# A change to a kernel

A Trainium2 kernel in raw Bass. Each change is traced through the code before it is run; then its result is given, and at the end why.

## The inputs

The reference program's inputs, by name, type and shape:

~~~text
x: float32 [1354, 128]
adj: float32 [1354, 1354]
L0_gnn_W: float32 [128, 128]
L0_gnn_B: float32 [128]
L0_ffn_Wg: float32 [128, 8]
L0_ffn_bg: float32 [8]
L0_ffn_bias: float32 [8]
L0_ffn_W1: float32 [8, 128, 256]
L0_ffn_b1: float32 [8, 256]
L0_ffn_W2: float32 [8, 256, 128]
L0_ffn_b2: float32 [8, 128]
L1_gnn_gat_W: float32 [3, 128, 128]
L1_gnn_gat_a: float32 [3, 256, 1]
L1_gnn_edge_Wih: float32 [384, 128]
L1_gnn_edge_Whh: float32 [384, 128]
L1_gnn_edge_bih: float32 [384]
L1_gnn_edge_bhh: float32 [384]
L1_gnn_node_Wih: float32 [384, 128]
L1_gnn_node_Whh: float32 [384, 128]
L1_gnn_node_bih: float32 [384]
L1_gnn_node_bhh: float32 [384]
L1_ffn_router_w: float32 [8, 128]
L1_ffn_w1: float32 [8, 341, 128]
L1_ffn_w2: float32 [8, 128, 341]
L1_ffn_w3: float32 [8, 341, 128]
~~~

## The kernel

This version passes the check below. Parts that the changes do not touch are left out, as marked.

~~~python
from contextlib import ExitStack
import concourse.bass as bass
from concourse import mybir
F32 = mybir.dt.float32
F32R = mybir.dt.float32r
BF16 = mybir.dt.bfloat16
I32 = mybir.dt.int32
ALU = mybir.AluOpType
ACT = mybir.ActivationFunctionType
AX = mybir.AxisListType
P = 128
N = 1354
T = -(-N // P)
NP = T * P
CW = 512
C = -(-N // CW)
E = 8
H0 = 256
M0 = H0 // P
H1 = 341
M1 = -(-H1 // P)
K = 3
NONE = 1.0e30
SIGN = -(1 << 31)
PARTS = 3
def rows(t):
    return min(P, N - t * P)
def width(c):
    return min(CW, N - c * CW)
def cols(c):
    return slice(c * CW, c * CW + width(c))
def tiles(c):
    return range(c * CW // P, min(T, (c + 1) * CW // P))
# ... lines 34 to 38 left out
RING1 = 5
PIECES = C * T
def beside(c, i):
# ... lines 42 to 67 left out
    return plan.get(i, [])
LN_ORDER = [(0, c) for c in range(C)] + [(1, 0)]
# ... lines 70 to 75 stand in the diff
    with ExitStack() as ctx:
        def sb(name, shape, dt=F32):
# ... lines 78 to 90 stand in the diff
                        used += n
                assert used <= bytes_, (slot, used, bytes_)
            sb(slot, [P, bytes_ // 4])
            return out
        xT = sb("xT", [P, N])
        zT = sb("zT", [P, NP])
        gruw = sb("gruw", [P, 2, 3 * P])
        hTok = sb("hTok", [P, T, P])
        regL = sb("regL", [P, 6 * CW])
        regR = sb("regR", [P, 1030])
        ident = sb("ident", [P, P])
        sel6 = sb("sel6", [P, 6])
# ... lines 103 to 111 left out
        gru_c = sb("gru_c", [P, 2, 4])
# ... lines 113 to 115 left out
        dcol = sb("dcol", [P, T])
# ... lines 117 to 121 left out
        g16 = sb("g16", [P, 4, 16], F32R)
        rs = sb("rs", [P, 2, 4])
# ... lines 124 to 147 stand in the diff
            [("hW", [P, T, K * P], F32)],
        ])
        (w_ring, masks, eplus) = place("slotE", N * 4, [
            [("w_ring", [P, 2, CW], F32)],
            [("masks", [P, 2, N], BF16)],
            [("eplus", [P, N], F32)],
        ])
        xc_ring = regL[:, 0:2 * CW].rearrange("p (r n) -> p r n", r=2)
# ... lines 156 to 163 stand in the diff
        rank = regR[:, 0:2 * 4 * E * E].rearrange("p (i n) -> p i n", i=2)
        u = regR[:, 512:512 + T * 6].rearrange("p (t j) -> p t j", t=T)
        ur = regR[:, 580:580 + T * 6].rearrange("p (t j) -> p t j", t=T)
        S = [S_a[:, 0, :], S_a[:, 1, :], hTok[:, :, :].rearrange("p t n -> p (t n)")]
        bk = [ctx.enter_context(nc.psum_tensor(f"bank{i}", [P, CW], F32)) for i in range(8)]
        B_SIDE = bk[0]
        B_GNN, B_Y0 = bk[2], bk[3]
        B_GATE = [bk[4], bk[1]]
        B_H = bk[5:8]
        B_MSG = [bk[1], bk[3], bk[4]]
# ... lines 174 to 185 stand in the diff
            x1_ready x2_ready x3_ready x4_ready
# ... lines 187 to 202 stand in the diff
                full = (T - 1) * P
                sp.dma_start(adjT[:, 0:T - 1, cols(c)],
                             adjT_d[0:full, cols(c)].rearrange("(t p) n -> p t n", p=P)).then_inc(s[f"adjT_in{c}"], 16)
                sp.dma_start(adjT[0:N - full, T - 1, cols(c)], adjT_d[full:N, cols(c)]).then_inc(s[f"adjT_in{c}"], 16)
            sp.dma_start(xT[:, :], xT_d).then_inc(s["x_in"], 16)
            sp.dma_start(Wl0[:, :], W_d).then_inc(s["wts0_in"], 16)
            sp.dma_start(rowW[0:1, 0:P], B_d).then_inc(s["wts0_in"], 16)
            sp.dma_start(rowW[0:1, P:P + E], bg_d).then_inc(s["wts0_in"], 16)
            sp.dma_start(rowW[0:1, P + E:P + 2 * E], bias_d).then_inc(s["wts0_in"], 16)
# ... lines 212 to 223 left out
            sp.dma_start(ga[:, :], ga_d).then_inc(s["gat_in"], 16)
            for n, (bi, bh) in enumerate([(ebih_d, ebhh_d), (nbih_d, nbhh_d)]):
                sp.dma_start(gru_b[:, n, 0, :], bi).then_inc(s["gru_in"], 16)
                sp.dma_start(gru_b[:, n, 1, :], bh).then_inc(s["gru_in"], 16)
            sp.dma_start(gruw[:, 0, :], eWih_d).then_inc(s["gru_in"], 16)
            sp.dma_start(gruw[:, 1, :], eWhh_d).then_inc(s["gru_in"], 16)
            sp.wait_ge(s["x2_ready"], C)
            sp.wait_ge(s["hw_ps"], T)
            for t in range(T):
                sp.dma_start(adjR[0:rows(t), t, :], adj_d[t * P:t * P + rows(t), :]).then_inc(s[f"adjR_in{t // 4}"], 16)
# ... lines 234 to 242 stand in the diff
                sp.dma_start(w2s[0:r, :, m, :], w2_d[m * P:m * P + r, :, :]).then_inc(s["w2_in"], 16)
            sp.wait_ge(s["gat_mm"], K * C)
            sp.dma_start(rw[:, :], rw_d).then_inc(s["rw_in"], 16)
            for c in range(C):
                sp.wait_ge(s["x4_ready"], c + 1)
                sp.dma_start(out_d[:, cols(c)], xT[:, cols(c)]).then_inc(s["out_done"], 16)
            sp.wait_ge(s["out_done"], 16 * C)
        @block.gpsimd
        def _(pool):
# ... lines 252 to 274 left out
            for t in range(T):
                r = rows(t)
                blk = adjR[0:r, t, t * P:t * P + r]
                pool.wait_ge(s["dcol_set"], t + 1)
# ... lines 279 to 285 stand in the diff
        CONSTS = 2 + 2 + PARTS
        @block.scalar
        def _(act):
            def ln_square(l, c):
                n, w = LN_AT[l, c], width(c)
                at(act, "ln_xc", n + 1)
                at(act, "ln_z", n - 1)
                nc.scalar.activation(y_ring[:, n % 2, 0:w], xc_ring[:, n % 2, 0:w], ACT.Square).then_inc(s["ln_sq"], 1)
            def ln_rsqrt(l, c):
                n, w = LN_AT[l, c], width(c)
                at(act, "ln_var", n + 1)
                nc.scalar.activation(v_ring[:, n % 2, 0:w], ln_bank(l, c)[:, 0:w], ACT.Ln, bias=eps[:, 0:1]).then_inc(s["ln_log"], 1)
                at(act, "ln_log", n + 1)
                nc.scalar.activation(y_ring[:, n % 2, 0:w], v_ring[:, n % 2, 0:w], ACT.Exp, scale=-0.5).then_inc(s["ln_y0"], 1)
# ... lines 300 to 332 left out
            def router_exp(n):
                at(act, "route_d", n + 1)
                k = len(tiles(n % C)) * E
                nc.scalar.activation(rt[:, 1, 0:k], rt[:, 0, 0:k], ACT.Exp).then_inc(s["route_e"], 1)
            def side(task):
                kind = task[0]
                if kind == "sens":
                    first_reciprocal(task[1] + 2)
                    sensitivity(task[1] + 1)
                elif kind == "center":
                    ln_square(*task[1:])
                elif kind == "var":
                    ln_rsqrt(*task[1:])
                elif kind == "route":
                    router_exp(task[1])
                elif kind == "htok":
                    h_tokens(task[1])
                elif kind == "hw":
                    head_products(task[1])
# ... lines 352 to 371 left out
            for q in range(TILES0):
# ... lines 373 to 376 left out
                nc.scalar.activation(hr_ring[:, q % RING0, 0:w], B_H[q % 3][:, 0:w], ACT.Relu,
                                     bias=b1c[:, e * M0 + m:e * M0 + m + 1]).then_inc(s["h_relu"], 1)
                for task in beside(c, q % (E * M0)):
                    side(task)
            side(("center", 2, C - 1))
            side(("var", 2, C - 1))
            side(("htok", C - 1))
# ... lines 384 to 429 stand in the diff
                if g < K * T:
                    r = rows(g % T)
                    at(act, "s_set", g + 1)
                    row = S[g % 3][0:r, 0:N]
                    nc.scalar.activation(row, row, ACT.Exp, bias=lowest[0:r, g:g + 1], scale=-1.0,
                                         accum_out=den[0:r, g:g + 1]).then_inc(s["p_set"], 1)
                if g >= 2:
# ... lines 437 to 443 stand in the diff
                        if t % 4 == 0 and v == 0:
                            at(act, "gat_mm", k * C + c - 1)
                        nb = min(4, T - 4 * v)
# ... lines 447 to 474 stand in the diff
            def take_side(name, count):
                at(pe, *side_free[0])
                side_free[0] = (name, count)
# ... lines 478 to 505 left out
            def route(n):
                l, c = divmod(n, C)
                at(pe, "ln_z", LN_AT[2 * l + 1, c] + 1)
                take_side("logits_read", n + 1)
                for i, t in enumerate(tiles(c)):
                    o = B_SIDE[:, i * E:(i + 1) * E]
                    mm = nc.tensor.matmul(o, zT[:, t * P:(t + 1) * P], (Wg, rw)[l][:, :], start=True, stop=(l == 1))
                    if l == 0:
                        mm = nc.tensor.matmul(o, one[0:1, 0:1].to_broadcast([1, P]), rowW[0:1, P:P + E], start=False, stop=True)
                mm.then_inc(s["logits_ps"], 1)
                at(pe, "gates_set", n + 1)
                take_side("gt_set", n + 1)
                for i, t in enumerate(tiles(c)):
                    mm = nc.tensor.transpose(B_SIDE[0:16, i * P:(i + 1) * P], g16[:, i, :].bitcast(F32), ident[:, :])
                mm.then_inc(s["gt_ps"], 1)
            def h_tokens(c):
                at(pe, "ln_z", LN_AT[2, c] + 1)
                take_side("htok_set", c + 1)
                for i, t in enumerate(tiles(c)):
                    mm = nc.tensor.transpose(B_SIDE[:, i * P:(i + 1) * P], zT[:, t * P:(t + 1) * P], ident[:, :])
# ... lines 526 to 530 left out
            def side(task):
                kind = task[0]
                if kind == "piece":
                    piece(task[1])
                elif kind == "mean":
                    ln_mean(*task[1:])
                elif kind == "var":
                    ln_var(*task[1:])
                elif kind == "route":
                    route(task[1])
                elif kind == "htok":
                    h_tokens(task[1])
                elif kind == "hw":
                    head_products(task[1])
# ... lines 545 to 607 left out
            def neighbours(j):
# ... lines 609 to 620 left out
                for c in range(C):
                    mm = nc.tensor.matmul(B_E18[c][0:18, 0:width(c)], u18[0:r, j, 0, :], masks[0:r, j % 2, cols(c)],
# ... lines 623 to 637 left out
            nc.tensor.matmul(B_SIDE[0:1, 0:1], negtot[:, 0:1], one[:, 0:1], start=True, stop=True).then_inc(s["neg_ps"], 1)
            at(pe, "flag_set", 1)
            any_negative = pe.value_load(flag[0:1, 0:1], min_val=0, max_val=1)
            at(pe, "e18_set", C)
            with pe.If(any_negative == 1):
                for j in range(T):
                    r = rows(j)
                    at(pe, "nmask_set", j + 1)
                    for c in range(C):
                        mm = nc.tensor.matmul(B_E18[c][0:18, 0:width(c)], u18[0:r, j, 1, :], masks[0:r, j % 2, cols(c)],
# ... lines 648 to 692 stand in the diff
                    at(pe, "q_set", h + 1)
                    for v in range(3):
                        at(pe, "tr_set", 3 * (h - 1) + v + 1)
                        for i in range(min(4, T - 4 * v)):
# ... lines 697 to 727 stand in the diff
                r, w = min(P, H1 - m * P), width(c)
                first = e == 0 and m == 0
# ... lines 730 to 732 left out
                nc.tensor.matmul(B_Y1[:, 0:w], w2s[0:r, e, m, :], m1_ring[0:r, q % RING1, 0:w], start=first,
                                 stop=(e == E - 1 and m == M1 - 1)).then_inc(s["y1_mm"], 1)
            for q in range(TILES1):
                c, e, m = q // (E * M1), q // M1 % E, q % M1
                r, w = min(P, H1 - m * P), width(c)
                if m == 0:
                    at(pe, "s_gated", (q // M1 - 1) * M1)
                    nc.tensor.matmul(B_GATE[q // M1 % 2][:, 0:w], sel16[:, e:e + 1].to_broadcast([16, P]), GT1[:, c, 0:w],
                                     start=True, stop=True).then_inc(s["gate1_ps"], 1)
                    if c == 0:
                        at(pe, "w13_lo", e + 1)
# ... lines 744 to 748 left out
                exact(B_H1[q % 2][0:r, 0:w], (w13hi[:, e, 0, f], w13lo[:, e, 0, f]), x, True, True).then_inc(s["h1_ps"], 1)
                at(pe, "m_set", q - 1)
# ... lines 751 to 756 stand in the diff
        def _(dve):
            def ln_center(l, c):
# ... lines 759 to 761 left out
                nc.vector.tensor_tensor(xc_ring[:, n % 2, 0:w], xT[:, cols(c)], ln_bank(l, c)[:, 0:w], ALU.subtract).then_inc(s["ln_xc"], 1)
# ... lines 763 to 810 left out
            def link(ins):
                step[0] += 1
                ins.then_inc(s["route_step"], 1)
                dve.wait_ge(s["route_step"], step[0])
# ... lines 815 to 859 left out
                nc.vector.tensor_copy(gt, B_SIDE[0:16, 0:k * P]).then_inc(s["gt_set"], 1)
            usw = [u18[:, :, sg, :].rearrange("p t (r j) -> p t r j", r=PARTS) for sg in range(2)]
            def split_u(c):
                a, b = c * 4, c * 4 + len(tiles(c))
                at(dve, "hw_set", 2 * b)
                for part in range(PARTS):
                    src = (u if part == 0 else ur)[:, a:b, :]
                    link(nc.vector.tensor_copy(usw[0][:, a:b, part, :], src))
                    if part + 1 < PARTS:
                        link(nc.vector.tensor_tensor(ur[:, a:b, :], src, usw[0][:, a:b, part, :], ALU.subtract))
                for half in range(2):
                    nc.vector.tensor_copy(usw[1][:, a:b, :, half * K:(half + 1) * K],
                                          usw[0][:, a:b, :, (1 - half) * K:(2 - half) * K]).then_inc(s["u18_set"], 1)
            def positive(j):
                r = rows(j)
                at(dve, "mask_used", j - 1)
                at(dve, "offdiag_set", j + 1)
                if j == 0:
                    at(dve, "gnn_mm", PIECES)
                nc.vector.tensor_scalar(masks[0:r, j % 2, :], adjT[0:r, j, :], 0.0, None, ALU.is_gt).then_inc(s["mask_set"], 1)
# ... lines 880 to 900 left out
            nc.vector.tensor_copy(sel16[:, :], sel16f[:, :]).then_inc(s["sel16_set"], 1)
# ... lines 902 to 933 left out
            for q in range(TILES0):
# ... lines 935 to 939 left out
                nc.vector.tensor_tensor(hr, hr, B_GATE[q // M0 % 2][:, 0:w], ALU.mult).then_inc(s["h_gated"], 1)
                if c and q % (E * M0) == 0:
                    x2(c - 1)
                for task in beside(c, q % (E * M0)):
# ... lines 944 to 983 stand in the diff
            any_negative = dve.value_load(flag[0:1, 0:1], min_val=0, max_val=1)
            with dve.If(any_negative == 1):
                for j in range(T):
                    r = rows(j)
                    at(dve, "nmask_used", j - 1)
                    nc.vector.tensor_scalar(masks[0:r, j % 2, :], adjT[0:r, j, :], 0.0, None, ALU.is_lt).then_inc(s["nmask_set"], 1)
                for c in range(C):
# ... lines 991 to 1031 stand in the diff
                with dve.If(any_negative == 1):
                    n = 8 * g
                    for i in range(2):
# ... lines 1035 to 1045 left out
                dve.sem_inc(s["s_set"], 1)
            def attend(g):
                t = g % T
                r = rows(t)
                at(dve, "p_set", g + 1)
                nc.vector.reciprocal(rden[0:r, g:g + 1], den[0:r, g:g + 1]).then_inc(s["rden_set"], 1)
                at(dve, "rden_set", g + 1)
# ... lines 1053 to 1080 stand in the diff
                sg = s1_ring[0:r, q % 4, 0:w]
                at(dve, "gate1_ps", q // M1 + 1)
                at(dve, "s_silu", q + 1)
                nc.vector.tensor_tensor(sg, sg, B_GATE[q // M1 % 2][0:r, 0:w], ALU.mult).then_inc(s["s_gated"], 1)
                at(dve, "s_gated", q + 1)
# ... lines 1086 to 1091 stand in the diff
            at(dve, "y1_mm", TILES1)
            nc.vector.tensor_tensor(xT[:, cols(C - 1)], xT[:, cols(C - 1)], B_Y1[:, 0:width(C - 1)], ALU.add).then_inc(s["x4_ready"], 1)
def kernel(**inputs):
# ... lines 1095 to 1132 left out
    for name, a in laid.items():
        a = _np.ascontiguousarray(a)
        arrays[f"in_{name}"] = a
        args.append(nc.dram_tensor(f"in_{name}", a.shape, _mybir.dt.from_np(a.dtype), kind="ExternalInput").ap())
    args.append(nc.dram_tensor("outT", (128, 1354), _mybir.dt.float32, kind="ExternalOutput").ap())
# ... lines 1138 to 1140 left out
~~~

## The check

Each version is built for the chip and then run in the instruction-level simulator with its race detector on. The run must end, and the outputs must be finite and agree with the reference within bounds. A version can fail by a data race, a semaphore race, a deadlock, NaN or inf, wrong values, a read of memory that it has not written, or a refusal by the build. The simulator fills memory that was never written with NaN and refuses most reads of bytes that still belong to an earlier tile. The race detector takes semaphore waits and drains, with what follows from them, as order. Queue order serves between TensorE's matmuls and transposes, except in the row-tile case below; on another engine it does not order a compute instruction's write after an earlier compute instruction's read, whatever the distance. It also counts as data races, when nothing orders them, two engines on one PSUM bank and 32-partition quadrant, reads included; two matmuls from different row tiles of one tiling mode into one bank and quadrant; and two Pool instructions in which different Q7 cores both read or both write the same 16 partitions, the cores being counted from each operand's start partition. A wait on an engine's compute instruction covers its earlier compute instructions. Most reads of SBUF or PSUM bytes last written under another tensor's name are refused, padding included.

## Change 1, to the kernel above

~~~diff
--- before.py
+++ after.py
@@ -70,6 +70,32 @@
 LN_ORDER += [x[1:] for c in range(C) for i in range(E * M0) for x in beside(c, i) if x[0] == "mean"]
 LN_ORDER += [(2, C - 1)] + [(3, c) for c in range(C)]
 LN_AT = {key: n for n, key in enumerate(LN_ORDER)}
+def attention_sums():
+    steps, waiting = [[] for _ in range(K * T + 3)], []
+    for g in range(K * T + 3):
+        if g >= 3:
+            k, t = divmod(g - 3, T)
+            if t % 4 == 3 or t == T - 1:
+                waiting += [(k, t // 4, j) for j in range(T)]
+        n = 3 if g < (K - 1) * T + 9 else 4 if g < K * T + 2 else len(waiting)
+        steps[g], waiting = waiting[:n], waiting[n:]
+    assert not waiting
+    return steps
+SUMS = attention_sums()
+def at_step(g):
+    k, t = divmod(g, T)
+    out = []
+    if k == 0 and t < 2 * C:
+        out.append(("update" if t % 2 else "gates", 0, t // 2))
+    if g == K * T:
+        out.append(("gates", 1, 0))
+    if g == K * T + 1:
+        out.append(("update", 1, 0))
+    return out
+AFTER = [("gates", 1, 1), ("update", 1, 1), ("mean", 3, 0), ("center", 3, 0), ("gates", 1, 2), ("update", 1, 2),
+         ("table",), ("mean", 3, 1), ("center", 3, 1), ("var", 3, 0), ("scale", 3, 0), ("route", C)]
+BESIDE1 = {1: [("var", 3, 1)], 2: [("scale", 3, 1)], 4: [("mean", 3, 2), ("center", 3, 2)], 6: [("var", 3, 2)],
+           7: [("scale", 3, 2)], 10: [("route", C + 1)], 14: [("route", C + 2)]}
 def build(nc, xT_d, adjT_d, adj_d, W_d, B_d, Wg_d, bg_d, bias_d, W1_d, b1_d, W2_d, b2_d,
           gW_d, gWT_d, ga_d, eWih_d, eWhh_d, ebih_d, ebhh_d, nWih_d, nWhh_d, nbih_d, nbhh_d,
           rw_d, w1_d, w3_d, w2_d, out_d):
@@ -78,13 +104,16 @@
             return ctx.enter_context(nc.sbuf_tensor(name, shape, dt))
         def sem(name):
             return ctx.enter_context(nc.semaphore(name))
+        W13_AT = T * N * 6 // 4 - E * 2 * H1
         def place(slot, bytes_, variants):
             out = []
             for variant in variants:
                 used = 0
                 with ExitStack() as inner:
                     for name, shape, dt in variant:
-                        out.append(inner.enter_context(nc.sbuf_tensor(name, shape, dt)))
+                        tensor = inner.enter_context(nc.sbuf_tensor(name, shape, dt))
+                        if not name.startswith("pad"):
+                            out.append(tensor)
                         n = 2 if dt == BF16 else 4
                         for d in shape[1:]:
                             n *= d
@@ -124,24 +153,26 @@
         negsum = sb("negsum", [P, T])
         negtot = sb("negtot", [P, 1])
         flag = sb("flag", [1, 1], I32)
-        (adjT, qT, S_a, gt_edge, gt_node, z3hi, z3lo, s1_ring, m1_ring, GT1, rw) = place("slotA", T * N * 4, [
+        RINGQ = T * CW
+        (adjT, qT, S_a, gn_d, nsT, ge, z3hi, z3lo, GT1, rw, s1_ring, m1_ring) = place("slotA", T * N * 4, [
             [("adjT", [P, T, N], F32)],
-            [("qT", [P, 2, T, CW], F32), ("S_a", [P, 2, NP], F32)],
-            [("gt_edge", [P, 6, CW], F32)],
-            [("gt_node", [P, 6, CW], F32), ("z3hi", [P, N], F32R), ("z3lo", [P, N], F32R),
-             ("s1_ring", [P, 4, CW], F32), ("m1_ring", [P, RING1, CW], F32), ("GT1", [16, C, CW], F32R),
+            [("qT", [P, 2, T, CW], F32), ("S_a", [P, 2, NP], F32), ("gn_d", [P, CW], F32)],
+            [("pad1", [P, RINGQ], F32), ("nsT", [P, N], F32), ("ge", [P, 4, CW], F32)],
+            [("pad2", [P, RINGQ], F32), ("z3hi", [P, N], F32R), ("z3lo", [P, N], F32R), ("GT1", [16, C, CW], F32R),
              ("rw", [P, E], F32)],
+            [("s1_ring", [P, 4, CW], F32), ("m1_ring", [P, RING1, CW], F32)],
         ])
         (W1hi, W1lo, W2s, zhi, zlo, a_ring, t_ring, hr_ring, msg, GT0, Wl0, Wg, wcat, gWT, b2x, b2hi, b2lo,
-         adjR, mb, w13hi, w13lo, w2s, padX, w13) = place("slotB", T * N * 6, [
+         adjR, mb, gn, w13hi, w13lo, w2s, w13) = place("slotB", T * N * 6, [
             [("W1hi", [P, E, H0], F32R), ("W1lo", [P, E, H0], F32R), ("W2s", [P, E, M0, P], F32),
              ("zhi", [P, 2, CW], F32R), ("zlo", [P, 2, CW], F32R), ("a_ring", [P, 3, CW], F32),
              ("t_ring", [P, 3, CW], F32), ("hr_ring", [P, RING0, CW], F32), ("msg", [P, T, P], F32),
              ("GT0", [16, CW], F32R), ("Wl0", [P, P], F32), ("Wg", [P, E], F32), ("wcat", [P, 3 * P + 6], F32),
              ("gWT", [P, K, P], F32), ("b2x", [16, P], F32), ("b2hi", [16, P], F32R), ("b2lo", [16, P], F32R)],
             [("adjR", [P, T, N], F32), ("mb", [P, T, N], BF16)],
-            [("w13hi", [P, E, 2, H1], F32R), ("w13lo", [P, E, 2, H1], F32R), ("w2s", [P, E, M1, P], F32),
-             ("padX", [P, T * N - 4 * E * H1 - E * M1 * P], F32), ("w13", [P, E, 2, H1], F32)],
+            [("pad3", [P, T * N], F32), ("gn", [P, 3, CW], F32)],
+            [("w13hi", [P, E, 2, H1], F32R), ("w13lo", [P, E, 2, H1], F32R), ("w2s", [P, E, M1, P], F32)],
+            [("pad4", [P, W13_AT], F32), ("w13", [P, E, 2, H1], F32)],
         ])
         (W1f, hW) = place("slotH", T * K * P * 4, [
             [("W1f", [P, E, H0], F32)],
@@ -156,8 +187,9 @@
         y_ring = regL[:, 2 * CW:4 * CW].rearrange("p (r n) -> p r n", r=2)
         v_ring = regL[:, 4 * CW:6 * CW].rearrange("p (r n) -> p r n", r=2)
         e18 = regL[0:18, 0:N]
-        nsT = regL[:, N:2 * N]
-        eminus = nsT
+        e6 = regL[0:6, 0:N]
+        eminus = regL[:, N:2 * N]
+        GRU_BUF = [[ge[:, i, :] for i in range(4)], [gn[:, i, :] for i in range(3)] + [gn_d[:, :]]]
         HALF = N // 2
         neg_row = regR[:, 0:HALF]
         neg_mask = regR[:, HALF:HALF + (HALF + 1) // 2].bitcast(BF16)
@@ -174,12 +206,13 @@
         B_NS = bk[2:5]
         B_E18 = bk[5:8]
         B_ACC = bk[1:4]
-        B_R, B_Z, B_NI, B_NH = bk[5], bk[6], bk[7], bk[4]
+        B_R, B_Z, B_NI, B_NH, B_DIAG = bk[4], bk[1], bk[0], bk[4], bk[1]
+        B_EB = [bk[0], bk[4]]
         B_H1, B_H3, B_Y1 = [bk[5], bk[6]], [bk[7], bk[3]], bk[2]
         def ln_bank(l, c):
             return B_H[c] if l == 0 else B_SIDE
         names = """x_in adjT_in0 adjT_in1 adjT_in2 adjR_in0 adjR_in1 adjR_in2 wts0_in W1_in ffn0_in gat_in gru_in node_in
-            w13_in w2_in rw_in out_done const_raw const_set zpad_set sel16_set
+            w13_in0 w13_in1 w13_in2 w13_in3 w13_in4 w13_in5 w13_in6 w13_in7 w2_in rw_in out_done const_raw const_set zpad_set sel16_set
             ln_mean ln_xc ln_sq ln_var ln_log ln_y0 ln_step ln_z z_hi z_split
             bgs_set W1_split b2_split msg_ps msg_set
             r2_log y0_set y0_sign newton_t newton_y sens_arg sens_exp w_ready gnn_mm
@@ -187,16 +220,22 @@
             logits_ps logits_read route_d route_e route_step gates_set gt_ps gt_set
             gate_ps h_ps h_relu h_gated y_mm v_ps v_set htok_ps htok_set hw_ps hw_set u_step u18_set
             offdiag_set mask_set mask_used ns_mm ns_set e18_set neg_acc neg_max neg_ps flag_set
-            nmask_set nmask_used ne18_mm ne18_set
-            eb_ps eb_fifth eb_set nb_ps nb_fifth nb_set mb_set dcol_set row_diag_set spad_set
+            nmask_set nmask_used ne18_set
+            e6_ps e6_fifth e6_set eb_ps eb_set nb_ps nb_set mb_set dcol_set row_diag_set spad_set
             s_set neg_step p_set rden_set q_set tr_ps tr_set gat_mm es_set
-            gru_ps gru_t gru_a gru_n gru_step deb_ps x_edge gru_bias
+            gru_ps gru_t gru_a gru_n diag_ps x_edge gru_bias
             w13_hi w13_lo gate1_ps h1_ps h3_ps s_silu s_gated m_set y1_mm""".split()
         s = {n: sem(n) for n in names}
         def at(eng, name, value):
             if value > 0:
                 eng.wait_ge(s[name], value)
         block = ctx.enter_context(nc.Block())
+        def mask_tiles(e):
+            return -(-(W13_AT - T * N + (e + 1) * 2 * H1) * 2 // N)
+        def hi_tiles(e):
+            return -(-(e + 1) * 2 * H1 // N)
+        def lo_tiles(e):
+            return -(-(E + e + 1) * 2 * H1 // N)
         @block.sync
         def _(sp):
             def adjT_load(c):
@@ -234,9 +273,10 @@
             sp.wait_ge(s["x_edge"], C)
             sp.dma_start(gruw[:, 0, :], nWih_d).then_inc(s["node_in"], 16)
             sp.dma_start(gruw[:, 1, :], nWhh_d).then_inc(s["node_in"], 16)
-            sp.wait_ge(s["s_set"], K * T)
-            sp.dma_start(w13[:, :, 0, :], w1_d).then_inc(s["w13_in"], 16)
-            sp.dma_start(w13[:, :, 1, :], w3_d).then_inc(s["w13_in"], 16)
+            for e in range(E):
+                sp.wait_ge(s["s_set"], (K - 1) * T + mask_tiles(e))
+                sp.dma_start(w13[:, e, 0, :], w1_d[:, e, :]).then_inc(s[f"w13_in{e}"], 16)
+                sp.dma_start(w13[:, e, 1, :], w3_d[:, e, :]).then_inc(s[f"w13_in{e}"], 16)
             sp.wait_ge(s["q_set"], K * T)
             for m in range(M1):
                 r = min(P, H1 - m * P)
@@ -279,7 +319,7 @@
                 pool.wait_ge(s["neg_acc"], t + 1)
                 pool.affine_select(out=blk, in_=blk, compare_op=ALU.not_equal, fill=0.0, base=0, pattern=[[-1, r]],
                                    channel_multiplier=1).then_inc(s["row_diag_set"], 1)
-            pool.wait_ge(s["x_edge"], 1)
+            pool.wait_ge(s["ns_set"], 1)
             for i in range(2):
                 pool.memset(S[i][:, N:NP], 0.0).then_inc(s["spad_set"], 1)
             pool.memset(S[2][:, N:NP], 0.0).then_inc(s["spad_set"], 1)
@@ -384,46 +424,62 @@
             for t in tiles(C - 1):
                 side(("hw", t))
             act.preload_act_table_set("exp_and_others")
-            for c in range(C):
-                at(act, "ns_mm", c + 1)
-                nc.scalar.copy(nsT[:, cols(c)], B_NS[c][:, 0:width(c)]).then_inc(s["ns_set"], 1)
             for t in range(T):
                 r = rows(t)
                 at(act, f"adjR_in{t // 4}", 16 * len(tiles(t // 4)))
                 at(act, "neg_acc", t)
                 nc.scalar.activation(mb[0:r, t, :], adjR[0:r, t, :], ACT.Relu, scale=-1.0,
                                      accum_out=negsum[0:r, t:t + 1]).then_inc(s["neg_acc"], 1)
-            def gru(n, c, tmp, src):
+            at(act, "flag_set", 1)
+            any_negative = act.value_load(flag[0:1, 0:1], min_val=0, max_val=1)
+            with act.If(any_negative == 1):
+                at(act, "ne18_set", C)
+            for c in range(C):
+                at(act, "e6_ps", c + 1)
+                nc.scalar.mul(e6[:, cols(c)], B_E18[c][0:6, 0:width(c)], -0.2).then_inc(s["e6_fifth"], 1)
+            for c in range(C):
+                at(act, "ns_mm", c + 1)
+                at(act, "mask_set", T)
+                nc.scalar.copy(nsT[:, cols(c)], B_NS[c][:, 0:width(c)]).then_inc(s["ns_set"], 1)
+            def gates(n, c):
                 g, w = n * C + c, width(c)
+                tr, tz, _, es = GRU_BUF[n]
                 if n == 1:
                     at(act, "gat_mm", (K - 1) * C + c + 1)
-                    at(act, "gru_ps", g if c else 0)
-                    nc.scalar.mul(src, B_ACC[c][:, 0:w], 1.0 / K).then_inc(s["es_set"], 1)
+                    at(act, "x3_ready", c)
+                    at(act, "x_edge", C)
+                    nc.scalar.mul(es[:, 0:w], B_ACC[c][:, 0:w], 1.0 / K).then_inc(s["es_set"], 1)
                 at(act, "gru_ps", g + 1)
-                at(act, "x3_ready" if n else "x_edge", c)
-                nc.scalar.activation(tmp[:, 0, 0:w], B_R[:, 0:w], ACT.Tanh, scale=0.5,
-                                     bias=gru_c[:, n, 0:1]).then_inc(s["gru_t"], 1)
-                nc.scalar.activation(tmp[:, 1, 0:w], B_Z[:, 0:w], ACT.Tanh, scale=0.5,
-                                     bias=gru_c[:, n, 1:2]).then_inc(s["gru_t"], 1)
+                at(act, "x_edge", min(g, C))
+                nc.scalar.activation(tr[:, 0:w], B_R[:, 0:w], ACT.Tanh, scale=0.5, bias=gru_c[:, n, 0:1]).then_inc(s["gru_t"], 1)
+                nc.scalar.activation(tz[:, 0:w], B_Z[:, 0:w], ACT.Tanh, scale=0.5, bias=gru_c[:, n, 1:2]).then_inc(s["gru_t"], 1)
+            def update(n, c):
+                g, w = n * C + c, width(c)
+                a = GRU_BUF[n][2][:, 0:w]
                 at(act, "gru_a", g + 1)
-                nc.scalar.activation(tmp[:, 3, 0:w], tmp[:, 2, 0:w], ACT.Tanh,
-                                     bias=gru_c[:, n, 2:3]).then_inc(s["gru_n"], 1)
-            at(act, "flag_set", 1)
-            any_negative = act.value_load(flag[0:1, 0:1], min_val=0, max_val=1)
+                nc.scalar.activation(a, a, ACT.Tanh, bias=gru_c[:, n, 2:3]).then_inc(s["gru_n"], 1)
+            def gat_side(task):
+                if task[0] == "gates":
+                    gates(*task[1:])
+                elif task[0] == "update":
+                    update(*task[1:])
+                elif task[0] == "table":
+                    act.preload_act_table_set("natural_log_exp_and_others")
+                else:
+                    side(task)
             def score_rows(k):
                 for c in range(C):
                     at(act, "eb_ps", C * k + c + 1)
                     if c == 0:
                         at(act, "s_set", T * k)
                         at(act, "mask_used", T)
-                    nc.scalar.mul(eplus[:, cols(c)], B_SIDE[:, 0:width(c)], -0.2).then_inc(s["eb_fifth"], 1)
+                    nc.scalar.copy(eplus[:, cols(c)], B_EB[(C * k + c) % 2][:, 0:width(c)]).then_inc(s["eb_set"], 1)
                 with act.If(any_negative == 1):
                     for c in range(C):
                         at(act, "nb_ps", C * k + c + 1)
-                        nc.scalar.mul(eminus[:, cols(c)], B_SIDE[:, 0:width(c)], -0.2).then_inc(s["nb_fifth"], 1)
+                        nc.scalar.copy(eminus[:, cols(c)], B_EB[0][:, 0:width(c)]).then_inc(s["nb_set"], 1)
             at(act, "gru_bias", 1)
-            for c in range(C):
-                gru(0, c, gt_edge, None)
+            done = 0
             for g in range(K * T + 2):
                 if g < K * T and g % T == 0:
                     score_rows(g // T)
@@ -437,7 +493,7 @@
                     h = g - 2
                     k, t = divmod(h, T)
                     r, c = rows(t), t // 4
-                    if h == 0:
+                    if h == 4:
                         at(act, "x_edge", C)
                     for v in range(3):
                         at(act, "tr_ps", 3 * h + v + 1)
@@ -447,28 +503,29 @@
                         nc.scalar.copy(qT[:, (k * C + c) % 2, 4 * v:4 * v + nb, (t % 4) * P:(t % 4) * P + r],
                                        B_H[v][:, 0:nb * P].rearrange("p (b i) -> p b i", b=nb)[:, :, 0:r]
                                        ).then_inc(s["tr_set"], 1)
-            at(act, "gat_mm", K * C)
-            for c in range(C):
-                gru(1, c, gt_node, gt_node[:, 5, 0:width(c)])
-                if c:
-                    ln_square(3, c - 1)
-                for e in range(c * E // C, (c + 1) * E // C):
-                    at(act, "w13_in", 32)
-                    at(act, "q_set", K * T)
-                    nc.scalar.copy(w13hi[:, e, :, :], w13[:, e, :, :]).then_inc(s["w13_hi"], 1)
-            act.preload_act_table_set("natural_log_exp_and_others")
-            ln_rsqrt(3, 0)
-            ln_square(3, C - 1)
-            for c in range(1, C):
-                ln_rsqrt(3, c)
-            for c in range(C):
-                router_exp(C + c)
+                for task in at_step(g):
+                    gat_side(task)
+                while done < E and g >= (K - 1) * T + mask_tiles(done) + 2:
+                    at(act, f"w13_in{done}", 32)
+                    at(act, "q_set", (K - 1) * T + hi_tiles(done))
+                    nc.scalar.copy(w13hi[:, done, :, :], w13[:, done, :, :]).then_inc(s["w13_hi"], 1)
+                    done += 1
+            assert done >= E - 2
+            for task in AFTER:
+                gat_side(task)
+                if done < E:
+                    at(act, f"w13_in{done}", 32)
+                    at(act, "q_set", (K - 1) * T + hi_tiles(done))
+                    nc.scalar.copy(w13hi[:, done, :, :], w13[:, done, :, :]).then_inc(s["w13_hi"], 1)
+                    done += 1
             for q in range(TILES1):
                 c, m = q // (E * M1), q % M1
                 r, w = min(P, H1 - m * P), width(c)
                 at(act, "h1_ps", q + 1)
                 at(act, "m_set", q - 3)
                 nc.scalar.activation(s1_ring[0:r, q % 4, 0:w], B_H1[q % 2][0:r, 0:w], ACT.Silu).then_inc(s["s_silu"], 1)
+                for task in BESIDE1.get(q, []):
+                    side(task)
         @block.tensor
         def _(pe):
             side_free = [("ln_z", 0)]
@@ -648,45 +705,69 @@
                                               start=(j == 0), stop=(j == T - 1))
                     mm.then_inc(s["nmask_used"], 1)
                 at(pe, "ne18_set", C)
-            def score_rows(k):
-                for c in range(C):
-                    take_side("eb_set", C * k + c + 1)
-                    nc.tensor.matmul(B_SIDE[:, 0:width(c)], sel6[0:18, k:k + 1].to_broadcast([18, P]),
-                                     e18[:, cols(c)], start=True, stop=True).then_inc(s["eb_ps"], 1)
+            for c in range(C):
+                nc.tensor.matmul(B_E18[c][0:6, 0:width(c)], sel6[0:18, :], e18[:, cols(c)], start=True, stop=True
+                                 ).then_inc(s["e6_ps"], 1)
+            def score_row(n):
+                k, c = divmod(n, C)
+                at(pe, "eb_set", n - 1)
+                if n == 1:
+                    at(pe, "ns_set", C)
+                if k == 1 and c == 0:
+                    at(pe, "x_edge", C)
+                if k >= 1 and c == 1:
+                    with pe.If(any_negative == 1):
+                        at(pe, "nb_set", C * k)
+                at(pe, "e6_set", c + 1)
+                nc.tensor.matmul(B_EB[n % 2][:, 0:width(c)], ident[0:6, k:k + 1].to_broadcast([6, P]),
+                                 e6[:, cols(c)], start=True, stop=True).then_inc(s["eb_ps"], 1)
+            def negative_rows(k):
                 with pe.If(any_negative == 1):
                     for c in range(C):
                         at(pe, "eb_set", C * (k + 1))
                         at(pe, "nb_set", C * k + c)
-                        nc.tensor.matmul(B_SIDE[:, 0:width(c)], sel6[0:18, K + k:K + k + 1].to_broadcast([18, P]),
-                                         e18[:, cols(c)], start=True, stop=True).then_inc(s["nb_ps"], 1)
+                        nc.tensor.matmul(B_EB[0][:, 0:width(c)], ident[0:6, K + k:K + k + 1].to_broadcast([6, P]),
+                                         e6[:, cols(c)], start=True, stop=True).then_inc(s["nb_ps"], 1)
                     at(pe, "nb_set", C * (k + 1))
-            def gru(n, c, src):
+            def gates(n, c):
                 g, w = n * C + c, width(c)
-                at(pe, "gru_n", g)
-                at(pe, "gru_a", g)
+                src = GRU_BUF[1][3][:, 0:w] if n else nsT[:, cols(c)]
+                at(pe, "x3_ready" if n else "x_edge", c)
+                at(pe, "eb_set", C * K if n else C)
+                if n:
+                    at(pe, "node_in", 32)
+                    at(pe, "es_set", c + 1)
+                else:
+                    at(pe, "gru_in", 96)
+                    at(pe, "ns_set", C)
                 hz = zT[:, cols(c)]
                 for b, i in ((B_R, 0), (B_Z, 1)):
                     nc.tensor.matmul(b[:, 0:w], gruw[:, 0, i * P:(i + 1) * P], src, start=True, stop=False)
                     nc.tensor.matmul(b[:, 0:w], gruw[:, 1, i * P:(i + 1) * P], hz, start=False, stop=True)
-                nc.tensor.matmul(B_NI[:, 0:w], gruw[:, 0, 2 * P:3 * P], src, start=True, stop=True)
-                nc.tensor.matmul(B_NH[:, 0:w], gruw[:, 1, 2 * P:3 * P], hz, start=True, stop=True).then_inc(s["gru_ps"], 1)
-                take_side("x3_ready" if n else "x_edge", c + 1)
+                nc.tensor.matmul(B_NI[:, 0:w], gruw[:, 0, 2 * P:3 * P], src, start=True, stop=True).then_inc(s["gru_ps"], 1)
+            def update(n, c):
+                g, w = n * C + c, width(c)
+                at(pe, "gru_t", 2 * (g + 1))
+                nc.tensor.matmul(B_NH[:, 0:w], gruw[:, 1, 2 * P:3 * P], zT[:, cols(c)], start=True, stop=True)
                 for i, t in enumerate(tiles(c)):
                     r = rows(t)
-                    mm = nc.tensor.matmul(B_SIDE[:, i * P:i * P + r], dcol[0:r, t:t + 1].to_broadcast([r, P]),
+                    mm = nc.tensor.matmul(B_DIAG[:, i * P:i * P + r], dcol[0:r, t:t + 1].to_broadcast([r, P]),
                                           ident[0:r, 0:r], start=True, stop=True)
-                mm.then_inc(s["deb_ps"], 1)
-            pe.wait_ge(s["gru_in"], 96)
+                mm.then_inc(s["diag_ps"], 1)
+                side_free[0] = ("x3_ready" if n else "x_edge", c + 1)
+            def gat_side(task):
+                if task[0] == "gates":
+                    gates(*task[1:])
+                elif task[0] == "update":
+                    update(*task[1:])
+                else:
+                    side(task)
             at(pe, "dcol_set", T)
-            at(pe, "ns_set", C)
-            for c in range(C):
-                gru(0, c, nsT[:, cols(c)])
-            at(pe, "x_edge", C)
-            at(pe, "gru_n", C)
+            for n in range(C):
+                score_row(n)
+            negative_rows(0)
             pe.wait_ge(s["spad_set"], 3)
             for g in range(K * T + 3):
-                if g < K * T and g % T == 0:
-                    score_rows(g // T)
                 if 1 <= g <= K * T:
                     h = g - 1
                     r = rows(h % T)
@@ -697,31 +778,28 @@
                             j = 4 * v + i
                             mm = nc.tensor.transpose(B_H[v][:, i * P:i * P + r], S[h % 3][0:r, j * P:(j + 1) * P], ident[0:r, 0:r])
                         mm.then_inc(s["tr_ps"], 1)
-                if g >= 3:
-                    h = g - 3
-                    k, t = divmod(h, T)
-                    if t % 4 == 3 or t == T - 1:
-                        c = t // 4
-                        w = width(c)
-                        at(pe, "tr_set", 3 * (h + 1))
-                        for j in range(T):
-                            r = rows(j)
-                            mm = nc.tensor.matmul(B_ACC[c][:, 0:w], hW[0:r, j, k * P:(k + 1) * P], qT[0:r, (k * C + c) % 2, j, 0:w],
-                                                  start=(k == 0 and j == 0), stop=(k == K - 1 and j == T - 1))
+                k, t = divmod(g, T)
+                if k < K - 1 and t == T - 2:
+                    score_row(C * (k + 1))
+                    score_row(C * (k + 1) + 1)
+                if 1 <= k < K and t == 0:
+                    score_row(C * k + 2)
+                    negative_rows(k)
+                for k, c, j in SUMS[g]:
+                    r, w = rows(j), width(c)
+                    if j == 0:
+                        at(pe, "tr_set", 3 * (k * T + tiles(c)[-1] + 1))
+                        at(pe, "x_edge", C)
+                    mm = nc.tensor.matmul(B_ACC[c][:, 0:w], hW[0:r, j, k * P:(k + 1) * P], qT[0:r, (k * C + c) % 2, j, 0:w],
+                                          start=(k == 0 and j == 0), stop=(k == K - 1 and j == T - 1))
+                    if j == T - 1:
                         mm.then_inc(s["gat_mm"], 1)
-            pe.wait_ge(s["node_in"], 32)
-            for c in range(C):
-                at(pe, "es_set", c + 1)
-                gru(1, c, gt_node[:, 5, 0:width(c)])
-                if c:
-                    side(("mean", 3, c - 1))
-            side(("var", 3, 0))
-            side(("mean", 3, C - 1))
-            for c in range(1, C):
-                side(("var", 3, c))
-            pe.wait_ge(s["rw_in"], 16)
-            for c in range(C):
-                route(C + c)
+                for task in at_step(g):
+                    gat_side(task)
+            for task in AFTER:
+                if task == ("mean", 3, 0):
+                    pe.wait_ge(s["rw_in"], 16)
+                gat_side(task)
             pe.wait_ge(s["w2_in"], 16 * M1)
             def down1(q):
                 c, e, m = q // (E * M1), q // M1 % E, q % M1
@@ -751,6 +829,8 @@
                 exact(B_H3[q % 2][0:r, 0:w], (w13hi[:, e, 1, f], w13lo[:, e, 1, f]), x, True, True).then_inc(s["h3_ps"], 1)
                 if q >= LAG1:
                     down1(q - LAG1)
+                for task in BESIDE1.get(q, []):
+                    side(task)
             for q in range(TILES1 - LAG1, TILES1):
                 down1(q)
         @block.vector
@@ -944,40 +1024,42 @@
                     side(task)
             x2(C - 1)
             side(("center", 2, C - 1))
-            side(("scale", 2, C - 1))
-            for j in range(2, 4 + len(tiles(C - 1))):
-                positive(j)
-            split_u(C - 1)
-            for j in range(4 + len(tiles(C - 1)), T):
-                positive(j)
-            for t in range(T):
+            def row_diagonal(t):
                 r = rows(t)
                 at(dve, f"adjR_in{t // 4}", 16 * len(tiles(t // 4)))
-                if t == 0:
-                    at(dve, "ns_mm", C)
-                if t:
-                    at(dve, "dcol_set", t)
+                at(dve, "dcol_set", t)
                 nc.vector.tensor_tensor_reduce(rank[0:r, 0, 0:r], adjR[0:r, t, t * P:t * P + r], ident[0:r, 0:r], 1.0, 0.0,
                                                ALU.mult, ALU.add, dcol[0:r, t:t + 1]).then_inc(s["dcol_set"], 1)
-            for c in range(C):
-                at(dve, "mask_used", T)
-                nc.vector.tensor_copy(e18[:, cols(c)], B_E18[c][0:18, 0:width(c)]).then_inc(s["e18_set"], 1)
+            def edge_mask(t):
+                r = rows(t)
+                at(dve, "row_diag_set", t + 1)
+                at(dve, "neg_acc", t + 1)
+                nc.vector.tensor_scalar(mb[0:r, t, :], adjR[0:r, t, :], 0.0, NONE, ALU.is_le, ALU.mult).then_inc(s["mb_set"], 1)
+            side(("scale", 2, C - 1))
+            for j in range(2, T):
+                positive(j)
+                if j == 3 + len(tiles(C - 1)):
+                    split_u(C - 1)
+                for t in (2 * j - 10, 2 * j - 9):
+                    if 0 <= t < T:
+                        row_diagonal(t)
+                for t in (2 * j - 14, 2 * j - 13):
+                    if 0 <= t < T:
+                        edge_mask(t)
             dve.wait_ge(s["gru_in"], 96)
             for n in range(2):
                 link(nc.vector.tensor_tensor(gru_c[:, n, 0:2], gru_b[:, n, 0, 0:2], gru_b[:, n, 1, 0:2], ALU.add))
                 link(nc.vector.tensor_scalar(gru_c[:, n, 0:2], gru_c[:, n, 0:2], 0.5, None, ALU.mult))
                 link(nc.vector.tensor_copy(gru_c[:, n, 2:3], gru_b[:, n, 0, 2:3]))
                 nc.vector.tensor_copy(gru_c[:, n, 3:4], gru_b[:, n, 1, 2:3]).then_inc(s["gru_bias"], 1)
-            for t in range(T):
-                r = rows(t)
-                at(dve, "row_diag_set", t + 1)
-                at(dve, "neg_acc", t + 1)
-                nc.vector.tensor_scalar(mb[0:r, t, :], adjR[0:r, t, :], 0.0, NONE, ALU.is_le, ALU.mult).then_inc(s["mb_set"], 1)
             at(dve, "neg_acc", T)
             link(nc.vector.memset(negtot[:, :], 0.0))
             link(nc.vector.tensor_reduce(negtot[:, :], negsum[:, 0:T - 1], AX.X, ALU.max))
             nc.vector.tensor_tensor(negtot[0:rows(T - 1), :], negtot[0:rows(T - 1), :], negsum[0:rows(T - 1), T - 1:T],
                                     ALU.max).then_inc(s["neg_max"], 1)
+            for c in range(C):
+                at(dve, "mask_used", T)
+                nc.vector.tensor_copy(e18[:, cols(c)], B_E18[c][0:18, 0:width(c)]).then_inc(s["e18_set"], 1)
             at(dve, "neg_ps", 1)
             nc.vector.tensor_scalar(flag[0:1, 0:1], B_SIDE[0:1, 0:1], 0.0, None, ALU.is_gt).then_inc(s["flag_set"], 1)
             at(dve, "flag_set", 1)
@@ -991,41 +1073,38 @@
                     at(dve, "nmask_used", T)
                     at(dve, "e18_set", C)
                     nc.vector.tensor_tensor(e18[:, cols(c)], e18[:, cols(c)], B_E18[c][0:18, 0:width(c)], ALU.add).then_inc(s["ne18_set"], 1)
-            def gru(n, c, tmp):
+            for c in range(C):
+                at(dve, "e6_fifth", c + 1)
+                nc.vector.scalar_tensor_tensor(out=e6[:, cols(c)], in0=B_E18[c][0:6, 0:width(c)], scalar=-1.0, in1=e6[:, cols(c)],
+                                               op0=ALU.mult, op1=ALU.min).then_inc(s["e6_set"], 1)
+            for t in range(2 * (T - 1) - 12, T):
+                edge_mask(t)
+            def update(n, c):
                 g, w = n * C + c, width(c)
-                tr, tz, a, nn, d, _ = (tmp[:, i, 0:w] for i in range(6))
+                tr, tz, a, d = (x[:, 0:w] for x in GRU_BUF[n])
                 at(dve, "gru_t", 2 * (g + 1))
                 link(nc.vector.tensor_scalar(tr, tr, 0.5, 0.5, ALU.mult, ALU.add))
                 link(nc.vector.tensor_scalar(tz, tz, 0.5, 0.5, ALU.mult, ALU.add))
+                at(dve, "diag_ps", g + 1)
                 link(nc.vector.scalar_tensor_tensor(out=a, in0=B_NH[:, 0:w], scalar=gru_c[:, n, 3:4], in1=tr, op0=ALU.add, op1=ALU.mult))
                 nc.vector.tensor_tensor(a, a, B_NI[:, 0:w], ALU.add).then_inc(s["gru_a"], 1)
                 at(dve, "gru_n", g + 1)
-                link(nc.vector.tensor_tensor(d, zT[:, cols(c)], nn, ALU.subtract))
+                link(nc.vector.tensor_tensor(d, zT[:, cols(c)], a, ALU.subtract))
                 link(nc.vector.tensor_tensor(d, d, tz, ALU.mult))
-                link(nc.vector.tensor_tensor(d, d, nn, ALU.add))
-                at(dve, "deb_ps", g + 1)
-                link(nc.vector.tensor_tensor(d, d, B_SIDE[:, 0:w], ALU.mult))
-                nc.vector.tensor_tensor(xT[:, cols(c)], xT[:, cols(c)], d, ALU.add).then_inc(s["x_edge" if n == 0 else "x3_ready"], 1)
-            for c in range(C):
-                gru(0, c, gt_edge)
-            def leaky(dst, c, done, k):
-                nc.vector.scalar_tensor_tensor(out=dst[:, cols(c)], in0=B_SIDE[:, 0:width(c)], scalar=-1.0, in1=dst[:, cols(c)],
-                                               op0=ALU.mult, op1=ALU.min).then_inc(s[done], 1)
-            def score_rows(k):
-                for c in range(C):
-                    at(dve, "eb_fifth", C * k + c + 1)
-                    leaky(eplus, c, "eb_set", k)
-                at(dve, "eb_set", C * (k + 1))
-                with dve.If(any_negative == 1):
-                    for c in range(C):
-                        at(dve, "nb_fifth", C * k + c + 1)
-                        leaky(eminus, c, "nb_set", k)
-                    at(dve, "nb_set", C * (k + 1))
+                link(nc.vector.tensor_tensor(d, d, a, ALU.add))
+                link(nc.vector.tensor_tensor(d, d, B_DIAG[:, 0:w], ALU.mult))
+                nc.vector.tensor_tensor(xT[:, cols(c)], xT[:, cols(c)], d, ALU.add).then_inc(s["x3_ready" if n else "x_edge"], 1)
+            def gat_side(task):
+                if task[0] == "update":
+                    update(*task[1:])
+                elif task[0] != "gates":
+                    side(task)
             def scores(g):
                 t = g % T
                 r = rows(t)
                 row, low = S[g % 3][0:r, 0:N], lowest[0:r, g:g + 1]
                 at(dve, "tr_ps", 3 * (g - 2))
+                at(dve, "mb_set", t + 1)
                 nc.vector.tensor_tensor_reduce(row, eplus[0:r, :], mb[0:r, t, :], 1.0, 3.0e38,
                                                ALU.add, ALU.min, low).then_inc(s["neg_step"], 1)
                 at(dve, "neg_step", g + 1)
@@ -1053,28 +1132,31 @@
                 row = S[g % 3][0:r, 0:N]
                 nc.vector.scalar_tensor_tensor(out=row, in0=row, scalar=rden[0:r, g:g + 1], in1=adjR[0:r, t, :],
                                                op0=ALU.mult, op1=ALU.mult).then_inc(s["q_set"], 1)
-            dve.wait_ge(s["mb_set"], T)
-            for g in range(K * T + 1):
+            done = 0
+            def split_lo():
+                at(dve, "w13_hi", done + 1)
+                at(dve, "q_set", (K - 1) * T + lo_tiles(done))
+                nc.vector.tensor_tensor(w13lo[:, done, :, :], w13[:, done, :, :], w13hi[:, done, :, :].bitcast(F32),
+                                        ALU.subtract).then_inc(s["w13_lo"], 1)
+            for g in range(K * T + 2):
                 if g < K * T:
                     if g % T == 0:
-                        score_rows(g // T)
+                        at(dve, "eb_set", C * (g // T + 1))
+                        with dve.If(any_negative == 1):
+                            at(dve, "nb_set", C * (g // T + 1))
                     scores(g)
-                if g:
+                if 1 <= g <= K * T:
                     attend(g - 1)
-            for c in range(C):
-                gru(1, c, gt_node)
-                if c:
-                    side(("center", 3, c - 1))
-                for e in range(c * E // C, (c + 1) * E // C):
-                    at(dve, "w13_hi", e + 1)
-                    nc.vector.tensor_tensor(w13lo[:, e, :, :], w13[:, e, :, :], w13hi[:, e, :, :].bitcast(F32),
-                                            ALU.subtract).then_inc(s["w13_lo"], 1)
-            side(("scale", 3, 0))
-            side(("center", 3, C - 1))
-            for c in range(1, C):
-                side(("scale", 3, c))
-            for c in range(C):
-                route(C + c)
+                for task in at_step(g):
+                    gat_side(task)
+                while done < E and g >= (K - 1) * T + max(mask_tiles(done) + 3, lo_tiles(done) + 1):
+                    split_lo()
+                    done += 1
+            for task in AFTER:
+                gat_side(task)
+                if done < E:
+                    split_lo()
+                    done += 1
             for q in range(TILES1):
                 c, e, m = q // (E * M1), q // M1 % E, q % M1
                 r, w = min(P, H1 - m * P), width(c)
@@ -1086,6 +1168,8 @@
                 at(dve, "h3_ps", q + 1)
                 at(dve, "y1_mm", q - RING1 + 1)
                 nc.vector.tensor_tensor(m1_ring[0:r, q % RING1, 0:w], sg, B_H3[q % 2][0:r, 0:w], ALU.mult).then_inc(s["m_set"], 1)
+                for task in BESIDE1.get(q, []):
+                    side(task)
                 if c and q % (E * M1) == LAG1 - 1:
                     at(dve, "y1_mm", c * E * M1)
                     nc.vector.tensor_tensor(xT[:, cols(c - 1)], xT[:, cols(c - 1)], B_Y1[:, 0:width(c - 1)], ALU.add).then_inc(s["x4_ready"], 1)
~~~

### Trace

1. Hunks in order.
- Schedule tables: `attention_sums`, `at_step`, `AFTER`, `BESIDE1` spread sums, GRU and layer-norm work over the attention loop and the code after it.
- Memory: slotA gains `gn_d`, `nsT`, `ge`; slotB gains `gn` and puts `w13` at its end; `pad` tensors are filtered out; `e6` aliases `e18` in `regL`.
- Banks: `B_R` 4, `B_Z` 1, `B_NI` 0, `B_NH` 4, `B_DIAG` 1, `B_EB` 0 and 4.
- Semaphores: `w13_in0..7`, `e6_ps/e6_fifth/e6_set`, `diag_ps`; `eb_fifth`, `nb_fifth`, `deb_ps` removed.
- Sync: `w13` loads per expert, after `mask_tiles`. Pool: pad memsets wait `ns_set` 1.
- Scalar: relu first, then `e6`, `nsT`; `score_rows` copies; side tasks in the loop.
- Tensor: `score_row(n)`, `negative_rows(k)`, `SUMS`, `gates`/`update`.
- Vector: interleaved `positive`, `row_diagonal`, `edge_mask`; `e6` minimum; `split_lo`; a loop that waits on `eb_set`.

2. Space. N=1354, T=11, C=3, K=3. Slot B holds 11·1354·6 = 89364 bytes. `W13_AT` = 22341 − 5456 = 16885 floats, so `pad4` is 67540 bytes and `w13` 21824, total 89364: exactly full, and `assert used <= bytes_` holds. Slot A holds 59576 bytes: `qT` 45056 + `S_a` 11264 + `gn_d` 2048 = 58368. The other variants are smaller. It fits.

3. Does `w13` overwrite masks still in use? Counted by the tensors' sizes, `mb` tile t begins at float 14894 + 677t. Expert 0 ends 2673 floats into that region, giving `mask_tiles` 4; expert 7 ends at 7447 = 11·677, giving 11. The sync wait is `s_set >= 22 + mask_tiles(e)`, so the last head's scores for those tiles are finished. For `w13hi`, expert 0 needs 1 tile and expert 7 needs 5; `lo_tiles` runs from 5 to 9. The `q_set` waits use these. Closed.

4. Do `nsT` and `ge` collide with `qT`? They occupy floats 5632 to about 9040, inside ring half 1. That half is first written for c=1, at h=4. The line `if h == 4: at(act, "x_edge", C)` closes this. `adjT` was in the same bytes: `at(act, "mask_set", T)` plus `ne18_set` in the negative branch covers its readers before `nsT` is written.

5. Can Pool clear `S[2][:, N:NP]`, which is `hTok`, while neighbour matmuls of c=1 and 2 still read it? Pool waits `ns_set` 1, and the copy for c=0 waits for `ns_mm` only up to 1 directly. But the scalar engine has already waited `e6_ps` up to 3, and the `e6` matmuls come after the neighbour matmuls on TensorE. The Trainium skill on TensorE states that matmuls complete in program order. Closed.

6. Does `e6`, over `e18`, lose data? The matmul reads `e18[:, cols(c)]` and increments `e6_ps`; the scalar write waits `e6_ps` c+1. DVE reads after `e6_fifth` c+1, and the row matmul after `e6_set` c+1. Partitions start at 0 for every operand, and `ident[0:6, k:k+1]` selects one row. Closed.

7. Banks at the loop's start. Row 0 goes to bank 0 after PE's wait on `flag_set`; row 1 to bank 4 after `ns_set` C, which frees `B_NS[2]`. Row 2 uses bank 0 after `eb_set` 1. `gates(0, 0)` waits `eb_set` 3 before banks 4, 1, 0. `update` waits `gru_t` before banks 4 and 1 are reused; the next `gates` waits `x_edge` c. The first `SUMS` group starts at g=6 with `x_edge` C, so bank 1 is free for `B_ACC[0]`. Closed.

8. First trips of the loop. g=0: DVE passes `eb_set` 3 and runs `scores(0)`; ACT exponentiates and runs gates. g=1: DVE runs `scores(1)`, then `attend(0)`, so `q_set` is 1. PE transposes h=0, then runs `update(0, 0)`, giving `diag_ps` 1; ACT's tanh answers `gru_a` with `gru_n`. DVE adds into `xT`. The trips at g=2 to 5 follow the same form. No cycle here.

9. Score rows of head 1. Does PE issue all three before anything depends on them? At g=9, k=0 and t=9=T−2, so `score_row(3)` and `score_row(4)` run: `eb_ps` reaches 5. Their waits, among them `x_edge` 3 and `eb_set` 2 and 3, are met from head 0. The third row is `score_row(C * k + 2)`, that is `score_row(5)`, under `1 <= k < K and t == 0`, so at g=11.

10. PE at g=11. The first block is `if 1 <= g <= K * T`, with h=10, and it runs `at(pe, "q_set", h + 1)`, i.e. `q_set >= 11`, before the transposes. `score_row(5)` stands after that block. PE therefore needs `q_set` 11 before `eb_ps` can become 6.

11. DVE at g=11. `g % T == 0`, so it first runs `at(dve, "eb_set", C * (g // T + 1))`, i.e. `eb_set >= 6`. Only after that come `scores(11)` and `attend(10)`. `attend(g)` gives one `q_set` increment, and `attend(0)` to `attend(9)` ran in trips 1 to 10, so `q_set` stands at 10. The eleventh comes from `attend(10)`, behind the wait for `eb_set` 6.

12. ACT at g=11. `score_rows(1)` waits `eb_ps` 4, copies (`s_set` 11 is met by `scores(10)`), then `eb_ps` 5, copies, and `eb_set` is 5. For c=2 it waits `eb_ps` 6. Could another instruction supply it? `eb_ps` is incremented only by `score_row`, and `eb_set` only by the `eplus` copy. The negative branch uses `nb_ps` and `nb_set`, so the flag value does not help.

13. The circle: PE waits `q_set` 11, held by DVE; DVE waits `eb_set` 6, held by ACT; ACT waits `eb_ps` 6, held by PE behind its `q_set` wait. Each wait stands in its engine's own instruction stream, so none can be passed. The removed code called `score_rows(g // T)` at the head of the PE trip, before the transposes, so all three rows preceded the `q_set` wait. The move breaks that.

14. Remaining places, briefly. In the node GRU, `B_Z` shares bank 1 with `B_ACC[0]`; `at(pe, "es_set", c + 1)` separates them. `gn` lies over `mb` tiles 0 to 2, whose last scores ACT has waited for by g=33. These parts come after g=11 and are never reached. In the DVE mask loop, the `row_diagonal` and `edge_mask` ranges cover t=0..10 and t=0..7, and the tail `range(8, 11)` finishes the masks.

15. Weighing. The checks before g=11 closed on printed lines. The cycle of steps 10 to 13 exists on every schedule and for either value of `any_negative`. Nothing ranks ahead of it among the lines traced; the omitted lines leave little room for an earlier race. The forecast is a hang at the first head boundary, with PE, DVE and ACT all waiting.

Verdict before the run: it deadlocks (chance of passing: 3 in 100).

### Result

The version deadlocked.

~~~text
DeadlockException: Deadlock detected!
simulate(): machine quiescent with 6 timeline(s) still parked — deadlock:
  Core 0: ACT waits for PE, PE waits for DVE, DVE waits for ACT.
  The program has branches, so an instruction said to be still to come may never run.
  Core 0: ACT is stuck at I-984 (TensorCopy, kernel.py:476): eb_ps (Sem193) is 5 and must be >= 6. PE I-2525 (Matmult, kernel.py:722) would add 1, but comes 13 instructions after I-2509, where PE is stuck; 3 more instructions would add to it.
  Core 0: PE is stuck at I-2509 (EventSemaphore, just before kernel.py:779): q_set (Sem205) is 10 and must be >= 11. DVE I-5219 (TensorScalarPtr, kernel.py:1133) would add 1, but comes 19 instructions after I-5187, where DVE is stuck; 22 more instructions would add to it.
  Core 0: DVE is stuck at I-5187 (CompareAndBranch, just before kernel.py:1108): eb_set (Sem194) is 5 and must be >= 6. ACT I-984 (TensorCopy, kernel.py:476) would add 1, but ACT is stuck at it; 3 more instructions would add to it.
  Core 0: SP is stuck at I-95 (DMACopy, kernel.py:278): s_set (Sem201) is 11 and must be >= 26. DVE I-5214 (EventSemaphore, just before kernel.py:1130) would add 1, but comes 17 instructions after I-5187, where DVE is stuck; 21 more instructions would add to it.
  Core 0: PL is stuck at I-6610 (EventSemaphore, just after kernel.py:325): barrier_Pool_Activation_PE_DVE_SP_gather (Sem96) is 0 and must be >= 4. ACT I-6601 (Drain, just after kernel.py:526) would add 1, but comes 317 instructions after I-984, where ACT is stuck; 3 more instructions would add to it.
~~~

## Trying a fix

Step 13 found it: `eb_ps` 6, `q_set` 11 and `eb_set` 6 form its circle. The third row must precede the transposes. Likewise at g=13, `gat_mm` 2 needs PE's trip-13 sums, behind transposes waiting for ACT's `tr_set` 34; four sums per trip finish group 1 at g=12.

~~~diff
--- before.py
+++ after.py
@@ -78,5 +78,5 @@
             if t % 4 == 3 or t == T - 1:
                 waiting += [(k, t // 4, j) for j in range(T)]
-        n = 3 if g < (K - 1) * T + 9 else 4 if g < K * T + 2 else len(waiting)
+        n = 4 if g < K * T + 2 else len(waiting)
         steps[g], waiting = waiting[:n], waiting[n:]
     assert not waiting
@@ -769,4 +769,8 @@
             pe.wait_ge(s["spad_set"], 3)
             for g in range(K * T + 3):
+                k, t = divmod(g, T)
+                if 1 <= k < K and t == 0:
+                    score_row(C * k + 2)
+                    negative_rows(k)
                 if 1 <= g <= K * T:
                     h = g - 1
@@ -779,11 +783,7 @@
                             mm = nc.tensor.transpose(B_H[v][:, i * P:i * P + r], S[h % 3][0:r, j * P:(j + 1) * P], ident[0:r, 0:r])
                         mm.then_inc(s["tr_ps"], 1)
-                k, t = divmod(g, T)
                 if k < K - 1 and t == T - 2:
                     score_row(C * (k + 1))
                     score_row(C * (k + 1) + 1)
-                if 1 <= k < K and t == 0:
-                    score_row(C * k + 2)
-                    negative_rows(k)
                 for k, c, j in SUMS[g]:
                     r, w = rows(j), width(c)
~~~

At g=11 PE waits only for `eb_set` 4, which ACT gives from the row of g=9, so `eb_ps` 6 precedes the `q_set` wait; g=22 is alike. With four sums per trip, groups 1, 2, 4 and 5 end at g=12, 15, 23 and 26, before ACT asks at g=13, 17, 24 and 28. The code after g=11, chiefly the node GRU and the aliased expert weights, has not yet run and carries the risk. Chance of passing: 77 in 100.

The patched version read memory that it had not written, or went out of bounds.

~~~text
RuntimeError: Attempt to read data for sbuf tensor GT1 (id: 48) accessed memory that's potentially conflicting with
  - qT (line 114, 
~~~

### A second try, on top of the first

The first fault is gone: the run passed every head boundary and reached the experts' gates, where a fault that it hid shows. The message is cut after `qT (line 114`, but names `GT1`. Both lie in slot A: `GT1` holds floats 8352 to 9887, inside ring half 1 of `qT` (5632 to 11263). In the version before the change, PE ran all three final routes first, and the next route's `take_side` waited for `gt_set` of the one before. Now `AFTER` ends with route C, which only records `gt_set` 4 in `side_free`. The gate matmul at q=0 reads `GT1[:, c, 0:w]` with no wait for DVE's copy, so the bytes still belong to `qT`. Chunk 1 is covered by route C+2 at q=14, chunk 2 by later `s_gated` waits. The gate matmul needs its own `gt_set` wait.

~~~diff
--- before.py
+++ after.py
@@ -816,4 +816,5 @@
                 if m == 0:
                     at(pe, "s_gated", (q // M1 - 1) * M1)
+                    at(pe, "gt_set", C + c + 1)
                     nc.tensor.matmul(B_GATE[q // M1 % 2][:, 0:w], sel16[:, e:e + 1].to_broadcast([16, P]), GT1[:, c, 0:w],
                                      start=True, stop=True).then_inc(s["gate1_ps"], 1)
~~~

PE at q=0 now waits for `gt_set` 4, which DVE gives in its last `AFTER` task from transposes PE has already issued, so no circle arises. At q=24 and q=48 the counts 5 and 6 come from routes at q=10 and q=14. Full chunks are written before being read. What remains is a further wait of the same kind among left-out lines, such as one on `z3hi` or `z3lo`, or a late ring hazard. Chance of passing: 76 in 100.

The patched version passed the check.

The last run confirms the three edits together: the moved row, the four-sum spread and the `gt_set` wait (the patched version was not run on a chip). It cures the faults but gives up the early three-sum spread. The sum change was never tested alone; its g=13 circle is recounted only. The `gt_set` wait is needed only at q=0. "PE waits only for `eb_set` 4" is false: `score_row(5)` also waits for `e6_set` 3, and in the negative branch `negative_rows(1)` waits for `eb_set` 6.

## Why change 1 failed

The deciding rule comes from the code and the first message: a blocked wait holds back everything later on its engine, so work that another engine needs before it can answer a wait must stand ahead of that wait. Before the change the row calls headed the trip. The sums followed the transposes then too, but a whole group ran in one trip, so group 1 ended at g=10, well before ACT's reuse of its ring half.

The second message shows another rule: recording a semaphore for the next user of a bank orders nothing until someone waits for it. `take_side` stores the `gt_set` wait for whoever next takes `B_SIDE`. The gate matmul writes `B_GATE` and reads `GT1`, so it does not collect that wait. Before the change the next route collected it ahead of all gates.

A chip would hang at the first fault too: the Trainium skill's page on debugging hangs names an unsatisfiable set of semaphore waits as a cause.

The trace in hindsight. The forecast of the first run was right, and steps 9 to 13 decided it. The message's SP line, `s_set` 11 against 26, also agrees with step 3's 22 + 4 and step 12's eleven scores. Recounted, one sentence is false: step 2 says of slot A that the other variants are smaller, but `adjT` takes 11·1354·4 = 59576 bytes, which fills the slot exactly and is more than 58368. Its conclusion that everything fits still holds.

The trace stopped looking too early after g=11. Step 14 passed over the later parts briefly and named neither the circle of the three-sum spread at g=13 nor the gate's missing `gt_set` wait, which the second run reported. The patched version ran the node GRU and the expert loop to the end, so no report stands against step 14's statements about them.

To carry over. When work is moved within one engine's loop trip, or spread over several trips, list the wait it now stands behind and follow that semaphore's next increment through the other engines at the boundary trip, to see whether it needs the moved work itself. List also the waits that the moved work used to make for the code after it.
